# A change to a kernel

A Trainium2 kernel in raw Bass. Each change is traced through the code before it is run; then its result is given, and at the end why.

## The inputs

From the reference program:

~~~python
kernel_name = 'mk_conv_preact_d1_conv_nchw384_r2_1af4f1'
_drawn_inputs = setup_inputs
def setup_inputs(seed: int=0):
    np.random.seed(seed)
    _w = jnp.asarray
    def _rec_inputs():
        import jax
        import jax.numpy as jnp
        _gk = jax.random.key(seed)
        x = -0.0003483 + 1 * jax.random.normal(jax.random.fold_in(_gk, 1), (16, 192, 48, 48), jnp.float32)
        return x
    x = _rec_inputs()
    def _L0_conv_setup():
        import jax, jax.numpy as jnp
        import numpy as np
        EPS = 1e-12
        key = jax.random.key(seed)
        k1, k2, k3 = jax.random.split(key, 3)
        b, c, H, W = (16, 192, 48, 48)
        heads = 8
        x = jax.random.normal(k1, (b, c, H, W), dtype=jnp.float32)
        w_qkv = jax.random.normal(k2, (c, 3 * c), dtype=jnp.float32) / np.sqrt(c)
        temperature = jnp.ones((1, heads, 1, 1), dtype=jnp.float32)
        w_out = jax.random.normal(k3, (c, c), dtype=jnp.float32) / np.sqrt(c)
        b_out = jnp.zeros((c,), dtype=jnp.float32)
        return {'x': x, 'w_qkv': w_qkv, 'temperature': temperature, 'w_out': w_out, 'b_out': b_out}
    _L0_conv_all = _L0_conv_setup()
    _L0_conv_in = {k: v for k, v in _L0_conv_all.items() if k in ('w_qkv', 'temperature', 'w_out', 'b_out')}
    del _L0_conv_all
    return {'x': x, 'L0_conv_w_qkv': _L0_conv_in['w_qkv'], 'L0_conv_temperature': _L0_conv_in['temperature'], 'L0_conv_w_out': _L0_conv_in['w_out'], 'L0_conv_b_out': _L0_conv_in['b_out']}
def setup_inputs(seed=0):
    import zlib
    import numpy as np
    out = dict(_drawn_inputs(seed))
    spreads = {'L0_conv_temperature': (1.0, 0.2), 'L0_conv_b_out': (0.0, 0.1)}
    factors = {}
    for name, (base, spread) in spreads.items():
        noise = np.random.default_rng([zlib.crc32(name.encode()), seed]).standard_normal(out[name].shape)
        drawn = base * np.exp(spread * noise) if base else spread * noise
        out[name] = jnp.asarray(drawn.astype(out[name].dtype))
    for name, factor in factors.items():
        out[name] = (out[name] * factor).astype(out[name].dtype)
    return out
~~~

## The kernel

This version passes the check below. Parts that the changes do not touch are left out, as marked.

~~~python
from contextlib import ExitStack
import numpy as np
import concourse.bass as bass
from concourse import mybir
ALU = mybir.AluOpType
ACT = mybir.ActivationFunctionType
F32 = mybir.dt.float32
F16 = mybir.dt.float16
BF16 = mybir.dt.bfloat16
AX_X = mybir.AxisListType.X
P = 128
HEADS = 8
CG = 6
GN_EPS = 1e-5
NORM_EPS = 1e-12
NX = 3
TOK_RING = 4
RING = 4
LOAD_LAG = 2
AHEAD = 3
XN_RING = 3
GN_COL = 400
X_SCALE = 1 / 8
M_SCALE = 8.0
W_SCALE = 16.0
A_SCALE = 16.0
NORM_FACTOR = W_SCALE * X_SCALE ** 2
LOGIT_FACTOR = NORM_FACTOR / (W_SCALE ** 2 * X_SCALE ** 2)
M_EVAC = M_SCALE / (W_SCALE ** 2 * A_SCALE)
G_C, G_HL, G_B = 192, 256, 448
PE_A = {0: ["flip"], 6: ["v"], 9: ["m"]}
PE_B = {0: ["gram"], 2: ["sums"], 4: ["w0"], 6: ["w1"], 12: ["scores"]}
ACT_A = {0: ["h6"], 2: ["h7"], 4: ["x8"], 6: ["exp", "h8"], 9: ["v"], 12: ["m"]}
ACT_B = ["x0", "t0", "t1", "t2", "h0", 1, 2, 3, 4, 5, "x6", "x7"]
POOL_B = ["power", 0, 1, 2, 3, 4, "norms", 5, 6, 7, 8]
VEC_A = {0: ["soft_in"], 3: ["soft_out"], 7: ["v"], 11: ["m"], 17: ["stats"]}
VEC_B = {0: ["gram"], 2: ["var"], 4: ["z"], 6: ["t0", "t1", "t2"], 12: ["bn", "bn", "bn", "bn", "norms"], 17: ["spread", "bn", "bn"]}
FIRST_PE_A = {14: ["wv"]}
FIRST_PE_B = {0: ["gram", "sums"], 2: ["w0"], 7: ["w1", "scores"]}
FIRST_ACT_A = {1: [6, 7], 2: [8], 3: [9, 10], 4: [11], 5: [12, 13], 6: [14], 7: [15, 16], 8: [17]}
FIRST_ACT_B = [0, 1, "t0", "t1", "t2", 2, 3, 4, 5, "x6", "x7"]
FIRST_POOL_B = ["power", 0, 1, 2, 3, 4, "norms", 5, 6, 7, 8]
FIRST_VEC_A = {17: ["bn"] * 10 + ["wv"] + ["bn"] * 4 + ["stats", "low0", "low1"]}
FIRST_VEC_B = {0: ["var", "gram", "z", "low2", "low3", "t0", "t1"], 1: ["t2", "bn", "bn", "bn", "bn", "low4", "low5", "bn", "bn",
                                                                        "norms", "spread"]}
BN_A = {1: 2, 5: 3, 9: 4, 13: 3}
BN_EARLY = 6
POOL_SECONDS = (3, 5)
LAST_PE_A = {0: ["m"]}
LAST_PE_B = {0: ["gram"], 2: ["w0"], 3: ["w1"], 5: ["scores"], 10: ["flip"], 14: ["v"]}
LAST_ACT_A = {0: ["m"]}
LAST_ACT_B = ["t0", "t1", "t2", "exp", "v"]
LAST_POOL_B = ["norms"]
LAST_VEC_A = {0: ["m"]}
LAST_VEC_B = {0: ["gram"], 2: ["z"], 3: ["t0", "t1", "t2"], 5: ["norms"], 8: ["spread"], 10: ["soft_in"], 12: ["soft_out"],
              15: ["v"]}
SUMS_AT = next(n for n, what in PE_B.items() if "sums" in what)
def preact_attention(nc, x, w_qkv, temperature, w_out, b_out, ident, ident16, groups, headmask, out):
    B, C, H, W = x.shape
    N = H * W
    D = C // HEADS
    C1 = C - P
    PAIRS = B // 2
    SLOTS = N // P
    HC = C // 2
    NH = HEADS // 2
    GROUPS = 3
    GW = N // GROUPS
    BW = GW // 2
    TILE = 3 * N
    OUTS = [(t, g * GW + k * BW) for g in range(GROUPS) for t in (0, 2, 1) for k in (0, 1)]
    NO = len(OUTS)
    CHUNKS = [(t, g) for g in range(GROUPS) for t in (0, 2, 1)]
    NC_ = len(CHUNKS)
    NB = N // BW
    MINIS = [(t, s) for s in range(NB) for t in (0, 2, 1)]
    FIRST = [(t, g) for t in (1, 0, 2) for g in range(GROUPS)]
    BY_POOL = [k for k, (t, s) in enumerate(MINIS) if t == 0 or (t == 2 and s in POOL_SECONDS)]
    BY_VECTOR = [k for k in range(len(MINIS)) if k not in BY_POOL]
    assert (SLOTS + NO) % RING == 0 and NO % RING == SLOTS % RING
    assert C == 192 and GW % P == 0 and SLOTS % 6 == 0 and PAIRS % 2 == 0
    x_d = x.rearrange("b c h w -> b c (h w)")
    o_d = out.rearrange("b c h w -> b c (h w)")
    with ExitStack() as ctx:
        def sb(name, shape, dt=F32):
            return ctx.enter_context(nc.sbuf_tensor(name, shape, dt))
        def sem(name):
            return ctx.enter_context(nc.semaphore(name))
        x_sb = sb("x_sb", [P, NX * TILE])
        h_sb = sb("h_sb", [P, 2, 3, N], F16)
        l_sb = sb("l_sb", [P, 2, 3, N], F16)
        hl = sb("hl", [P, 2, N], F16)
        xn = sb("xn", [P, XN_RING, GW])
        tok = sb("tok", [P, TOK_RING, 2, 384], F16)
        w0 = sb("w0", [P, 3 * C])
        w1 = sb("w1", [P, 3 * C])
        wh0 = sb("wh0", [P, 2 * C], F16)
        wl0 = sb("wl0", [P, 2 * C], F16)
        wh1 = sb("wh1", [P, 2 * C], F16)
        wl1 = sb("wl1", [P, 2 * C], F16)
        wmh = sb("wmh", [P, 2, 2 * C], F16)
        wml = sb("wml", [P, 2, 2 * C], F16)
        wvh = sb("wvh", [HC, 2, C], F16)
        wvl = sb("wvl", [HC, 2, C], F16)
        woh = sb("woh", [HC, 2, C + P], F16)
        wol = sb("wol", [HC, 2, C + P], F16)
        id16 = sb("id16", [P, P], F16)
        grp = sb("grp", [P, 6, P], BF16)
        mask = sb("mask", [HC, HC])
        id32 = sb("id32", [P, P])
        wo = sb("wo", [HC, 2, C])
        minus_half = sb("minus_half", [P, 1])
        bias = sb("bias", [P, 3])
        tmp2 = sb("tmp2", [HC, 2])
        temp4 = sb("temp4", [HC, 4])
        bnst = sb("bnst", [P, 3, NB * 6])
        mv = sb("mv", [P, 3, 2])
        msq = sb("msq", [P, 3])
        parts = sb("parts", [P, 3, 3, 2], BF16)
        res1 = sb("res1", [P, 3, 2])
        res2 = sb("res2", [P, 3, 2])
        gsum = sb("gsum", [P, 3, 2])
        gvar = sb("gvar", [P, 3])
        grs = sb("grs", [P, 3])
        nmean = sb("nmean", [P, 3])
        rb = sb("rb", [P, 2, 2, 3])
        e16 = sb("e16", [P, 2, 320], F16)
        q16 = sb("q16", [P, 2, 2, 256], F16)
        z16 = sb("z16", [P, 2, C], F16)
        tq = sb("tq", [P, 3, 2, 2 * C], F16)
        dg = sb("dg", [HC, 8, HC])
        n8 = sb("n8", [HC, 8])
        r8 = sb("r8", [HC, 8])
        rk = sb("rk", [HC, 4])
        qk_s = sb("qk_s", [HC, 4, HC])
        lg = sb("lg", [HC, 4, HC])
        mx = sb("mx", [HC, 4])
        sm = sb("sm", [HC, 4])
        ax = sb("ax", [HC, 2, 4, NH, D], F16)
        vh = sb("vh", [HC, 2, 2 * C], F16)
        vl = sb("vl", [HC, 2, 2 * C], F16)
        mh0 = sb("mh0", [P, 2, C], F16)
        ml0 = sb("ml0", [P, 2, C], F16)
        mh1 = sb("mh1", [P, 2, C], F16)
        ml1 = sb("ml1", [P, 3, P], F16)
        g_ps = ctx.enter_context(nc.psum_tensor("g_ps", [P, 2, 512], F32))
        s_ps = ctx.enter_context(nc.psum_tensor("s_ps", [P, 2, 512], F32))
        u_ps = ctx.enter_context(nc.psum_tensor("u_ps", [P, RING, 512], F32))
        z_ps = s_ps[:, 1, 0:C].bitcast(F16)
        def slot_ps(j):
            return u_ps[:, j % RING, 0:384].bitcast(F16)
        def slot_words(j):
            return u_ps[:, j % RING, 0:384]
        def block_ps(n):
            return u_ps[:, (SLOTS + n) % RING, 0:BW]
        qk_ps = s_ps[0:HC, :, 0:2 * C].rearrange("p b (j s c) -> p b j s c", j=2, s=2)
        kk_ps = g_ps[0:HC, 0, 0:2 * C].rearrange("p (b j c) -> p b j c", b=2, j=2)
        lz = s_ps[0:HC, 0, 4 * HC:5 * HC].rearrange("p (a d) -> p a d", a=4)
        ez = s_ps[0:HC, 1, 4 * HC:5 * HC].rearrange("p (a d) -> p a d", a=4)
        am = s_ps[0:HC, 1, 0:4 * HC].rearrange("p (a g d) -> p a g d", a=4, g=NH)
        def sums_ps(first):
            return s_ps[:, 1, GN_COL:GN_COL + 18] if first else u_ps[:, (SLOTS + SUMS_AT + 3) % RING, GN_COL:GN_COL + 18]
        c_group = sem("c_group")
        c_wo = sem("c_wo")
        c_in = sem("c_in")
        set_v = sem("set_v")
        fills = sem("fills")
        wv_tr = sem("wv_tr")
        x_in = [[[sem(f"x_in{t}_{g}_{m}") for m in (0, 1)] for g in range(GROUPS)] for t in range(3)]
        stored = [sem(f"stored{t}") for t in range(3)]
        hl_in = [sem(f"hl_in{g}") for g in range(GROUPS)]
        bn_done = sem("bn_done")
        aggr = sem("aggr")
        stat = sem("stat")
        gn_mm = sem("gn_mm")
        gstep = sem("gstep")
        norm = sem("norm")
        h_ok = sem("h_ok")
        xn_ok = sem("xn_ok")
        h0_ok = sem("h0_ok")
        xn0_pool = sem("xn0_pool")
        l0_pool = sem("l0_pool")
        xn0_vec = sem("xn0_vec")
        l0_vec = sem("l0_vec")
        high_ok = sem("high_ok")
        wv_ok = sem("wv_ok")
        l_ok = sem("l_ok")
        tr_mm = sem("tr_mm")
        tok_a = sem("tok_a")
        gram_mm = sem("gram_mm")
        e_ok = sem("e_ok")
        gfull = sem("gfull")
        gh_ok = sem("gh_ok")
        gl_ok = sem("gl_ok")
        z_mm = sem("z_mm")
        z_ok = sem("z_ok")
        t_mm = sem("t_mm")
        th_ok = sem("th_ok")
        tl_ok = sem("tl_ok")
        s_mm = sem("s_mm")
        r8_ok = sem("r8_ok")
        diag = sem("diag")
        qk_ok = sem("qk_ok")
        rk_ok = sem("rk_ok")
        flip_mm = sem("flip_mm")
        var_ok = sem("var_ok")
        grs_ok = sem("grs_ok")
        soft = sem("soft")
        exp_ok = sem("exp_ok")
        attn = sem("attn")
        v_mm = sem("v_mm")
        vh_ok = sem("vh_ok")
        vl_ok = sem("vl_ok")
        m_mm = sem("m_mm")
        mh_ok = sem("mh_ok")
        ml_ok = sem("ml_ok")
        out_mm = sem("out_mm")
        out_ok = sem("out_ok")
        STAT, GVAR, NORM, DIAG, SOFT, ATTN = 6, 4, 2, 3, 5, 6
        def need(eng, s, value):
            if not isinstance(value, int) or value > 0:
                eng.wait_ge(s, value)
        class Chain:
            def __init__(self, eng, s, base, length):
                self.eng, self.s, self.base, self.length, self.n = eng, s, base, length, 0
            def then(self, ins):
                ins.then_inc(self.s, 1)
                self.n += 1
                assert self.n <= self.length
                if self.n < self.length:
                    self.eng.wait_ge(self.s, self.base + self.n)
        def xcol(q, t, c, n):
            return x_sb[:, bass.ds((q % NX) * TILE + t * N + c, n)]
        def for_pairs(eng, step):
            for p in range(-1, PAIRS):
                step(p)
        def hooks(p, first, usual, last, last_step):
            at_end = isinstance(p, int) and p == last_step
            return first if isinstance(p, int) and p < 0 else last if at_end else usual
        block = ctx.enter_context(nc.Block())
        @block.sync
        def _(sp):
            def fixed(v):
                return v if isinstance(v, int) else sp.snap(v)
            def places(q):
                return [[fixed((q % NX) * TILE + t * N + g * GW) for t in range(3)] for g in range(GROUPS)]
            def images(q):
                return [fixed(2 * q + b) for b in (0, 1)]
            def ends(at, image, dram, t, c, n):
                rows = [(slice(0, P), slice(0, P), t // 2)] if t != 1 else \
                    [(slice(C1 * b, C1 * b + C1), slice(P, C), b) for b in (0, 1)]
                return [(x_sb[part, bass.ds(at[t], n)],
                         dram[bass.ds(image[b], 1), chan, c:c + n].rearrange("o c n -> (o c) n")) for part, chan, b in rows]
            def load(at, image, par, t, g):
                for chip, dram in ends(at[g], image, x_d, t, g * GW, GW):
                    sp.dma_start(chip, dram).then_inc(x_in[t][g][par], 16)
            def load_lower(g):
                chip, dram = ends(places(0)[g], images(0), x_d, 1, g * GW, GW)[0]
                sp.dma_start(chip, dram).then_inc(x_in[1][g][0], 16)
            def copy_parts(par, g):
                cols = slice(g * GW, g * GW + GW)
                for b in (0, 1):
                    for i, part in enumerate((h_sb, l_sb)):
                        sp.dma_start(hl[C1 * i:C1 * i + C1, b, cols], part[C1 * b:C1 * b + C1, par, 1, cols]
                                     ).then_inc(hl_in[g], 16)
            def step(p, par, more):
                at, image, done = places(p), images(p), [fixed((p + 1) * NO + 2 * k + 2) for k in range(NC_)]
                image_in = images(p + NX)
                halves = [fixed(p * NC_ + 3 * g + 3) for g in range(GROUPS)]
                landed = [fixed((p * GROUPS + g + 1) * (32 if t == 1 else 16)) for t, g in CHUNKS]
                for k in range(NC_ + LOAD_LAG):
                    if k < NC_:
                        t, g = CHUNKS[k]
                        sp.wait_ge(out_ok, done[k])
                        for chip, dram in ends(at[g], image, o_d, t, g * GW, GW):
                            sp.dma_start(dram, chip).then_inc(stored[t], 16)
                        if t == 1 and not (isinstance(p, int) and p + 1 == PAIRS):
                            sp.wait_ge(l_ok, halves[g])
                            copy_parts(1 - par, g)
                    if more and k >= LOAD_LAG:
                        t, g = CHUNKS[k - LOAD_LAG]
                        sp.wait_ge(stored[t], landed[k - LOAD_LAG])
                        load(at, image_in, 1 - par, t, g)
            for q in range(NX):
                if q == 1:
                    sp.dma_start(grp[:, :, :].rearrange("p a m -> p (a m)"), groups.bitcast(BF16)).then_inc(c_group, 16)
                    sp.dma_start(id16[:, :], ident16).then_inc(c_group, 16)
                    sp.dma_start(id32[:, :], ident).then_inc(c_group, 16)
                if q == 2:
                    sp.dma_start(w0[:, :], w_qkv[0:P, :]).then_inc(c_in, 16)
                    sp.dma_start(w1[0:C1, :], w_qkv[P:C, :]).then_inc(c_in, 16)
                    sp.dma_start(w1[C1:P, :], w_qkv[P:C, :]).then_inc(c_in, 16)
                    sp.dma_start(mask[:, :], headmask).then_inc(c_in, 16)
                    sp.dma_start(wo[:, :, :], w_out.rearrange("(j p) c -> p j c", j=2)).then_inc(c_in, 16)
                    with nc.allow_non_contiguous_dma(reason="biases and temperatures, once"):
                        sp.dma_start(bias[:, 0:1], b_out[0:P].rearrange("(p o) -> p o", o=1)).then_inc(c_in, 16)
                        sp.dma_start(bias[0:C1, 1:2], b_out[P:C].rearrange("(p o) -> p o", o=1)).then_inc(c_in, 16)
                        sp.dma_start(bias[C1:P, 1:2], b_out[P:C].rearrange("(p o) -> p o", o=1)).then_inc(c_in, 16)
                        t_d = temperature.rearrange("a (j g) b c -> (a b c g) j", j=2)
                        for g in range(NH):
                            sp.dma_start(tmp2[g * D:g * D + D, :], t_d[g:g + 1, :].to_broadcast([D, 2])).then_inc(c_in, 16)
                    sp.wait_ge(bn_done, 3)
                for t, g in FIRST if q == 0 else CHUNKS:
                    if q == 0 and t == 1:
                        load_lower(g)
                    else:
                        load(places(q), images(q), q % 2, t, g)
            for g in range(GROUPS):
                sp.wait_ge(l0_vec, sum(k < 6 * g + 6 for k in BY_VECTOR))
                copy_parts(0, g)
            for p in range(PAIRS):
                step(p, p % 2, p + NX < PAIRS)
            for t in range(3):
                sp.wait_ge(stored[t], PAIRS * GROUPS * (32 if t == 1 else 16))
        @block.gpsimd
        def _(pool):
            def first_split():
                pool.wait_ge(norm, NORM)
                for n, k in enumerate(BY_POOL):
                    t, part = MINIS[k]
                    cols, at = slice(part * BW, part * BW + BW), xn[:, n % XN_RING, 0:BW]
                    nc.gpsimd.tensor_scalar(at, xcol(0, t, part * BW, BW), rb[:, 0, 0, t:t + 1], rb[:, 0, 1, t:t + 1],
                                            ALU.mult, ALU.add).then_inc(xn0_pool, 1)
                    pool.wait_ge(xn0_pool, n + 1)
                    pool.wait_ge(h0_ok, k + 1)
                    nc.gpsimd.tensor_tensor(l_sb[:, 0, t, cols], at, h_sb[:, 0, t, cols], ALU.subtract).then_inc(l0_pool, 1)
            def high_constants():
                pool.wait_ge(c_in, 16 * (8 + NH))
                qk = slice(0, 2 * C)
                G = nc.gpsimd
                ch = Chain(pool, high_ok, 0, 8)
                ch.then(G.tensor_scalar(wh0[:, :], w0[:, qk], W_SCALE, None, ALU.mult))
                ch.then(G.tensor_scalar(wh1[:, :], w1[:, qk], W_SCALE, None, ALU.mult))
                for b in (0, 1):
                    r = slice(C1 * b, C1 * b + C1)
                    ch.then(G.tensor_scalar(wmh[r, b, :], w1[r, qk], W_SCALE, None, ALU.mult))
                ch.then(G.tensor_scalar(woh[:, :, 0:C], wo[:, :, :], W_SCALE, None, ALU.mult))
                ch.then(G.tensor_scalar(woh[:, :, C:C + P], wo[:, :, 0:P], W_SCALE, None, ALU.mult))
                ch.then(G.tensor_scalar(temp4[:, 0:2], tmp2[:, :], LOGIT_FACTOR, None, ALU.mult))
                ch.then(G.tensor_scalar(temp4[:, 2:4], tmp2[:, :], LOGIT_FACTOR, None, ALU.mult))
            def split(q, par, cs):
                for c in cs:
                    t, g = CHUNKS[c]
                    cols = slice(g * GW, g * GW + GW)
                    pool.wait_ge(h_ok, (q - 1) * NC_ + c + 1)
                    pool.wait_ge(xn_ok, (q - 1) * NC_ + c + 1)
                    nc.gpsimd.tensor_tensor(l_sb[:, par, t, cols], xn[:, c % XN_RING, :], h_sb[:, par, t, cols],
                                            ALU.subtract).then_inc(l_ok, 1)
            def group_power(q, par):
                pool.wait_ge(var_ok, q + 1)
                nc.gpsimd.tensor_tensor(grs[:, :], gvar[:, :], minus_half[:, :].to_broadcast([P, 3]), ALU.pow
                                        ).then_inc(grs_ok, 1)
                pool.wait_ge(grs_ok, q + 1)
                need(pool, h_ok, (q - 2) * NC_)
                ch = Chain(pool, norm, q * NORM, NORM)
                ch.then(nc.gpsimd.tensor_scalar(rb[:, par, 0, :], grs[:, :], X_SCALE, None, ALU.mult))
                ch.then(nc.gpsimd.tensor_tensor(rb[:, par, 1, :], nmean[:, :], rb[:, par, 0, :], ALU.mult))
            def norm_power(q):
                pool.wait_ge(diag, (q + 1) * DIAG)
                nc.gpsimd.tensor_tensor(r8[:, :], n8[:, :], minus_half[0:HC, :].to_broadcast([HC, 8]), ALU.pow
                                        ).then_inc(r8_ok, 1)
                pool.wait_ge(r8_ok, q + 1)
                pool.wait_ge(high_ok, 8)
                nc.gpsimd.tensor_tensor(rk[:, :], r8[:, 0:4], temp4[:, :], ALU.mult).then_inc(rk_ok, 1)
            def step(p, par=None, half=None):
                first = isinstance(p, int) and p < 0
                par = p % 2 if isinstance(p, int) else par
                if first:
                    group_power(0, 0)
                    first_split()
                    high_constants()
                more, norm_next = (not isinstance(p, int) or p + k < PAIRS for k in (1, 2))
                for what in hooks(p, FIRST_POOL_B, POOL_B, LAST_POOL_B, PAIRS - 2):
                    if isinstance(what, int):
                        if norm_next:
                            split(p + 2, par, [what])
                    elif what == "power":
                        if norm_next:
                            group_power(p + 2, par)
                    elif more:
                        norm_power(p + 1)
            pool.wait_ge(fills, 1)
            for_pairs(pool, step)
        @block.scalar
        def _(act):
            for g in range(GROUPS):
                act.dma_start(x_sb[C1:P, N + g * GW:N + g * GW + GW],
                              x_d[1:2, P:C, g * GW:g * GW + GW].rearrange("o c n -> (o c) n")).then_inc(x_in[1][g][0], 16)
            def chunk_value(q, par, c):
                t, g = CHUNKS[c]
                if c == 0:
                    act.wait_ge(norm, (q + 1) * NORM)
                if q == 1 and c < XN_RING:
                    act.wait_ge(l0_pool, len(BY_POOL))
                need(act, l_ok, (q - 1) * NC_ + c + 1 - XN_RING)
                nc.scalar.activation(xn[:, c % XN_RING, :], xcol(q, t, g * GW, GW), ACT.Identity,
                                     bias=rb[:, par, 1, t:t + 1], scale=rb[:, par, 0, t:t + 1]).then_inc(xn_ok, 1)
            def chunk_high(q, par, c):
                t, g = CHUNKS[c]
                nc.scalar.activation(h_sb[:, par, t, g * GW:g * GW + GW], xcol(q, t, g * GW, GW), ACT.Identity,
                                     bias=rb[:, par, 1, t:t + 1], scale=rb[:, par, 0, t:t + 1]).then_inc(h_ok, 1)
            def first_high(k):
                t, part = MINIS[k]
                cols = slice(part * BW, part * BW + BW)
                nc.scalar.activation(h_sb[:, 0, t, cols], xcol(0, t, part * BW, BW), ACT.Identity,
                                     bias=rb[:, 0, 1, t:t + 1], scale=rb[:, 0, 0, t:t + 1]).then_inc(h0_ok, 1)
            def split(q, par, what):
                t, g = CHUNKS[int(str(what)[-1])]
                if str(what)[0] != "x" and t == 0:
                    need(act, out_mm, (q - 2) * NO + (g + 1) * NO // GROUPS)
                if not isinstance(what, str) or what[0] == "x":
                    chunk_value(q, par, int(str(what)[-1]))
                if not isinstance(what, str) or what[0] == "h":
                    chunk_high(q, par, int(str(what)[-1]))
            def to_tok(q, j):
                act.wait_ge(tr_mm, q * SLOTS + j + 1)
                need(act, gram_mm, q * SLOTS + j + 1 - TOK_RING)
                nc.scalar.copy(tok[:, j % TOK_RING, :, :].rearrange("p b n -> p (b n)").bitcast(F32), slot_words(j)
                               ).then_inc(tok_a, 1)
            def exp(q):
                act.wait_ge(soft, (q + 1) * SOFT)
                nc.scalar.activation(ez[:, :, :], lz[:, :, :], ACT.Exp).then_inc(exp_ok, 1)
            def high_v(q):
                for b in (0, 1):
                    act.wait_ge(v_mm, 2 * q + b + 1)
                    nc.scalar.copy(vh[:, b, :], s_ps[0:HC, b, 0:2 * C]).then_inc(vh_ok, 1)
            def high_m(q):
                act.wait_ge(m_mm, 2 * q + 1)
                nc.scalar.mul(mh0[:, :, :].rearrange("p b c -> p (b c)"), s_ps[:, 0, 0:2 * C], M_EVAC).then_inc(mh_ok, 1)
                act.wait_ge(m_mm, 2 * q + 2)
                for b in (0, 1):
                    for i in (0, 1):
                        ins = nc.scalar.mul(mh1[C1 * i:C1 * i + C1, b, :], s_ps[C1 * b:C1 * b + C1, 1, 0:C], M_EVAC)
                ins.then_inc(mh_ok, 1)
            def small_gram(q):
                act.wait_ge(gram_mm, (q + 1) * SLOTS)
                for b in (0, 1):
                    nc.scalar.copy(e16[:, b, :], g_ps[:, b, G_C:512]).then_inc(e_ok, 1)
            def high_gram(q):
                for b in (0, 1):
                    act.wait_ge(gfull, 2 * q + b + 1)
                    nc.scalar.copy(q16[:, b, 0, :], g_ps[:, b, 0:256]).then_inc(gh_ok, 1)
            def high_t(q, k):
                src = g_ps[:, k, :] if k < 2 else s_ps[:, 0, :]
                act.wait_ge(t_mm, 3 * q + k + 1)
                nc.scalar.copy(tq[:, k, 0, :], src[:, 0:2 * C]).then_inc(th_ok, 1)
            small_steps = {"t0": lambda q: high_t(q, 0), "t1": lambda q: high_t(q, 1), "t2": lambda q: high_t(q, 2),
                           "exp": exp, "v": high_v, "m": high_m}
            def of_chunk(what):
                return isinstance(what, int) or what[0] in "xh"
            def step(p, par=None, half=None):
                first = isinstance(p, int) and p < 0
                loop = not isinstance(p, int)
                par = p % 2 if not loop else par
                gram, small, norm_next = loop or p + 1 < PAIRS, not first, loop or p + 2 < PAIRS
                if first:
                    act.wait_ge(norm, NORM)
                    for k in range(6):
                        first_high(k)
                for j in range(SLOTS):
                    if gram:
                        to_tok(p + 1, j)
                    for what in hooks(p, FIRST_ACT_A, ACT_A, LAST_ACT_A, PAIRS - 1).get(j, ()):
                        if first:
                            first_high(what)
                        elif of_chunk(what):
                            if gram:
                                split(p + 1, 1 - par, what)
                        elif small:
                            small_steps[what](p)
                if gram:
                    small_gram(p + 1)
                    high_gram(p + 1)
                for what in hooks(p, FIRST_ACT_B, ACT_B, LAST_ACT_B, PAIRS - 2):
                    if of_chunk(what):
                        if norm_next:
                            split(p + 2, par, what)
                    elif gram:
                        small_steps[what](p + 1)
            for_pairs(act, step)
        @block.vector
        def _(dve):
            V = nc.vector
            V.memset(minus_half[:, :], -0.5).then_inc(out_ok, NO)
            V.memset(wl1[C1:P, :], 0.0)
            for z in (wmh, wml):
                V.memset(z[C1:P, 0, :], 0.0)
                V.memset(z[0:C1, 1, :], 0.0)
            V.memset(ml1[:, :, :], 0.0).then_inc(fills, 1)
            qk = slice(0, 2 * C)
            def copy_bias():
                dve.wait_ge(c_in, 16 * (8 + NH))
                V.tensor_copy(bias[:, 2:3], bias[:, 0:1])
            def low(dst, src, hi):
                return V.scalar_tensor_tensor(out=dst, in0=src, scalar=W_SCALE, in1=hi, op0=ALU.mult, op1=ALU.subtract)
            def low_constant(n):
                dve.wait_ge(high_ok, 8)
                upper, lower = slice(0, C1), slice(C1, P)
                dst, src, hi = ((wl0[:, :], w0[:, qk], wh0[:, :]), (wl1[upper, :], w1[upper, qk], wh1[upper, :]),
                                (wml[upper, 0, :], w1[upper, qk], wmh[upper, 0, :]),
                                (wml[lower, 1, :], w1[lower, qk], wmh[lower, 1, :]),
                                (wol[:, :, 0:C], wo[:, :, :], woh[:, :, 0:C]),
                                (wol[:, :, C:C + P], wo[:, :, 0:P], woh[:, :, C:C + P]))[n]
                low(dst, src, hi).then_inc(set_v, 1)
            def value_weights():
                dve.wait_ge(wv_tr, 1)
                wv_ps = s_ps[0:HC, 0, 0:2 * C].rearrange("p (j c) -> p j c", j=2)
                V.tensor_scalar(wvh[:, :, :], wv_ps, W_SCALE, None, ALU.mult).then_inc(wv_ok, 1)
                dve.wait_ge(wv_ok, 1)
                low(wvl[:, :, :], wv_ps, wvh[:, :, :]).then_inc(wv_ok, 1)
            def first_value(i):
                t, part = MINIS[BY_VECTOR[i]]
                need(dve, l0_vec, i - 1)
                V.tensor_scalar(s_ps[:, i % 2, 0:BW], xcol(0, t, part * BW, BW), rb[:, 0, 0, t:t + 1], rb[:, 0, 1, t:t + 1],
                                ALU.mult, ALU.add).then_inc(xn0_vec, 1)
            def first_low(i):
                t, part = MINIS[BY_VECTOR[i]]
                cols = slice(part * BW, part * BW + BW)
                dve.wait_ge(xn0_vec, i + 1)
                dve.wait_ge(h0_ok, BY_VECTOR[i] + 1)
                V.tensor_tensor(l_sb[:, 0, t, cols], s_ps[:, i % 2, 0:BW], h_sb[:, 0, t, cols], ALU.subtract
                                ).then_inc(l0_vec, 1)
            def piece(q, k, last=None):
                (t, g), i = CHUNKS[k // 2], k % 2
                if i == 0:
                    dve.wait_ge(x_in[t][g][q % 2], (q // 2 + 1) * (32 if t == 1 else 16))
                part = 2 * g + i
                ins = V.bn_stats(bnst[:, t, 6 * part:6 * part + 6], xcol(q, t, part * BW, BW))
                if last is None and k % NB == NB - 1 or last:
                    ins.then_inc(bn_done, 1)
            def channel_stats(q):
                dve.wait_ge(bn_done, 3 * q + 3)
                V.memset(msq[:, :], 0.0)
                for t in range(3):
                    V.bn_aggr(mv[:, t, :], bnst[:, t, :]).then_inc(aggr, 1)
                dve.wait_ge(aggr, 3 * q + 3)
                ch = Chain(dve, stat, q * STAT, STAT)
                ch.then(V.tensor_tensor(msq[:, :], mv[:, :, 0], mv[:, :, 0], ALU.mult))
                ch.then(V.tensor_tensor(mv[:, :, 1], mv[:, :, 1], msq[:, :], ALU.add))
# ... lines 540 to 543 left out
            def group_variance(q, first):
                dve.wait_ge(gn_mm, q + 1)
                ch = Chain(dve, gstep, q * GVAR, GVAR)
                ch.then(V.tensor_reduce(gsum[:, :, :],
                                        sums_ps(first).rearrange("p (t a s) -> p t s a", t=3, a=3),
                                        AX_X, ALU.add))
                ch.then(V.tensor_scalar(gsum[:, :, :], gsum[:, :, :], 1 / CG, None, ALU.mult))
                ch.then(V.tensor_tensor(gvar[:, :], gsum[:, :, 0], gsum[:, :, 0], ALU.mult))
                ch.then(V.tensor_tensor(gvar[:, :], gsum[:, :, 1], gvar[:, :], ALU.subtract))
                dve.wait_ge(gstep, (q + 1) * GVAR)
                V.tensor_scalar(nmean[:, :], gsum[:, :, 0], -1.0, None, ALU.mult)
                V.tensor_scalar(gvar[:, :], gvar[:, :], GN_EPS, GN_EPS, ALU.add, ALU.max).then_inc(var_ok, 1)
            def norms(q):
                dve.wait_ge(s_mm, q + 1)
                one = id32[0:HC, 0:HC].unsqueeze(1).unsqueeze(1).to_broadcast([HC, 2, 2, HC])
                ch = Chain(dve, diag, q * DIAG, DIAG)
                V.tensor_tensor(dg[:, 4:8, :].rearrange("p (b j) c -> p b j c", b=2), qk_ps[:, :, :, 0, :], one, ALU.mult)
                ch.then(V.tensor_tensor(dg[:, 0:4, :].rearrange("p (b j) c -> p b j c", b=2), kk_ps, one, ALU.mult))
                ch.then(V.tensor_reduce(n8[:, :], dg[:, :, :], AX_X, ALU.add))
                ch.then(V.tensor_scalar(n8[:, :], n8[:, :], NORM_EPS ** 2 * NORM_FACTOR, None, ALU.max))
            def spread(q):
                dve.wait_ge(r8_ok, q + 1)
                V.tensor_tensor(qk_s[:, :, :].rearrange("p (b j) c -> p b j c", b=2), qk_ps[:, :, :, 1, :],
                                r8[:, 4:8].rearrange("p (b j) -> p b j", b=2).unsqueeze(3).to_broadcast([HC, 2, 2, HC]),
                                ALU.mult).then_inc(qk_ok, 1)
            def softmax_in(q):
                dve.wait_ge(flip_mm, q + 1)
                dve.wait_ge(rk_ok, q + 1)
                ch = Chain(dve, soft, q * SOFT, SOFT)
                ch.then(V.tensor_tensor(lg[:, :, :], s_ps[0:HC, 0, 0:4 * HC].rearrange("p (a c) -> p a c", a=4),
                                        mask[:, :].unsqueeze(1).to_broadcast([HC, 4, HC]), ALU.mult))
                ch.then(V.tensor_reduce(lz[:, :, :], lg[:, :, :].rearrange("p a (g d) -> p a d g", g=NH), AX_X, ALU.add))
                ch.then(V.tensor_tensor(lz[:, :, :], lz[:, :, :], rk[:, :].unsqueeze(2).to_broadcast([HC, 4, D]), ALU.mult))
                ch.then(V.tensor_reduce(mx[:, :], lz[:, :, :], AX_X, ALU.max))
                ch.then(V.tensor_tensor(lz[:, :, :], lz[:, :, :], mx[:, :].unsqueeze(2).to_broadcast([HC, 4, D]),
                                        ALU.subtract))
# ... lines 580 to 592 left out
            def low_v(q):
                for b in (0, 1):
                    dve.wait_ge(vh_ok, 2 * q + b + 1)
                    V.tensor_tensor(vl[:, b, :], s_ps[0:HC, b, 0:2 * C], vh[:, b, :], ALU.subtract).then_inc(vl_ok, 1)
            def low_m(q):
                def lowm(dst, src, hi):
                    return V.scalar_tensor_tensor(out=dst, in0=src, scalar=M_EVAC, in1=hi, op0=ALU.mult, op1=ALU.subtract)
                dve.wait_ge(mh_ok, 2 * q + 1)
                lowm(ml0[:, :, :].rearrange("p b c -> p (b c)"), s_ps[:, 0, 0:2 * C],
                     mh0[:, :, :].rearrange("p b c -> p (b c)")).then_inc(ml_ok, 1)
                dve.wait_ge(mh_ok, 2 * q + 2)
                l1 = ml1[:, :, :].rearrange("p t c -> p (t c)")
                lowm(l1[0:C1, 0:C], s_ps[0:C1, 1, 0:C], mh1[0:C1, 0, :])
                lowm(l1[C1:P, C:2 * C], s_ps[C1:P, 1, 0:C], mh1[C1:P, 1, :]).then_inc(ml_ok, 1)
            def low_gram(q):
                for b in (0, 1):
                    dve.wait_ge(gh_ok, 2 * q + b + 1)
                    V.tensor_tensor(q16[:, b, 1, :], g_ps[:, b, 0:256], q16[:, b, 0, :], ALU.subtract
                                    ).then_inc(gl_ok, 1)
            def z_copy(q):
                dve.wait_ge(z_mm, q + 1)
                V.tensor_copy(z16[:, :, :].rearrange("p b c -> p (b c)"), z_ps).then_inc(z_ok, 1)
            def low_t(q, k):
                src = g_ps[:, k, :] if k < 2 else s_ps[:, 0, :]
                dve.wait_ge(th_ok, 3 * q + k + 1)
                V.tensor_tensor(tq[:, k, 1, :], src[:, 0:2 * C], tq[:, k, 0, :], ALU.subtract).then_inc(tl_ok, 1)
            def result(q, n):
                (t, c), w = OUTS[n], BW
                dve.wait_ge(out_mm, q * NO + n + 1)
                xs = xcol(q, t, c, w)
                V.scalar_tensor_tensor(out=xs, in0=block_ps(n), scalar=bias[:, t:t + 1], in1=xs,
                                       op0=ALU.add, op1=ALU.add).then_inc(out_ok, 1)
# ... lines 625 to 627 left out
            def step(p):
                first, gram, small, norm_next = p < 0, p + 1 < PAIRS, p >= 0, p + 2 < PAIRS
                now = [(p + 2, k) for k in range(0 if first else BN_EARLY, 3 * NB)] if norm_next else []
                later = [(p + 3, k) for k in range(BN_EARLY)] if p + 3 < PAIRS else []
                def pieces(todo, count):
                    for _ in range(count if todo else 0):
                        piece(*todo.pop(0))
                def norm_step(what):
                    if what == "var":
                        group_variance(p + 2, first)
                    else:
                        channel_stats(p + 2)
                if first:
                    order = [CHUNKS.index(chunk) * 2 + i for chunk in FIRST for i in (0, 1)]
                    for n, k in enumerate(order):
                        piece(0, k, n % NB == NB - 1)
                    channel_stats(0)
                    group_variance(0, True)
                    pieces(now, 4)
                    dve.wait_ge(norm, NORM)
                    for i in range(0, len(BY_VECTOR), 2):
                        first_value(i)
                        first_value(i + 1)
                        first_low(i)
                        first_low(i + 1)
                    copy_bias()
                for j in range(SLOTS):
                    for what in hooks(p, FIRST_VEC_A, VEC_A, LAST_VEC_A, PAIRS - 1).get(j, ()):
                        if what == "stats":
                            if norm_next:
                                norm_step(what)
                        elif what == "bn":
                            pieces(now, 1)
                        elif what[0:3] == "low":
                            low_constant(int(what[3]))
                        elif what == "wv":
                            value_weights()
                        elif small:
                            small_steps[what](p)
                    pieces(now, 0 if first else BN_A.get(j, 0))
                assert not now
                for n in range(NO):
                    if small:
                        result(p, n)
                    for what in hooks(p, FIRST_VEC_B, VEC_B, LAST_VEC_B, PAIRS - 2).get(n, ()):
                        if what == "var":
                            if norm_next:
                                norm_step(what)
                        elif what == "bn":
                            pieces(later, 1)
                        elif what[0:3] == "low":
                            low_constant(int(what[3]))
                        elif gram:
                            small_steps[what](p + 1)
                assert not later
            for_pairs(dve, step)
        @block.tensor
        def _(pe):
            def mm(dst, lhs, rhs, start, stop=False):
                return nc.tensor.matmul(dst, lhs, rhs, start=start, stop=stop, skip_group_check=True)
            def transpose_wv():
                pe.wait_ge(c_in, 16 * (8 + NH))
                pe.wait_ge(l0_vec, len(BY_VECTOR))
                for j in (0, 1):
                    cols = slice(2 * C + HC * j, 2 * C + HC * j + HC)
                    nc.tensor.transpose(s_ps[0:HC, 0, C * j:C * j + P], w0[:, cols], id32[:, :])
                    last = nc.tensor.transpose(s_ps[0:HC, 0, C * j + P:C * j + C], w1[0:C1, cols], id32[0:C1, 0:C1])
                last.then_inc(wv_tr, 1)
            def group_sums(q, first):
                pe.wait_ge(stat, (q + 1) * STAT)
                if not first:
                    pe.wait_ge(out_ok, (q - 1) * NO + SUMS_AT)
                dst_ps = sums_ps(first)
                for dst, srcs in ((0, ((0, 0), (1, 4))), (1, ((1, 1), (0, 2), (2, 3))), (2, ((2, 0), (1, 5)))):
                    for k, (src, g) in enumerate(srcs):
                        last = mm(dst_ps[:, 6 * dst:6 * dst + 6], grp[:, g, :],
                                  parts[:, :, src, :], k == 0, k == len(srcs) - 1)
                last.then_inc(gn_mm, 1)
            def in_tok(q, j):
                pe.wait_ge(tok_a, q * SLOTS + j + 1)
            def transposes(q, par, j):
                if j < RING:
                    need(pe, out_ok, (q - 1) * NO + NO - RING + j + 1)
                else:
                    in_tok(q, j - RING)
                if q == 0 and j * P % BW == 0:
                    upto = 3 * (j * P // BW) + 3
                    pe.wait_ge(h0_ok, upto)
                    pe.wait_ge(l0_pool, sum(k < upto for k in BY_POOL))
                    pe.wait_ge(l0_vec, sum(k < upto for k in BY_VECTOR))
                elif q > 0 and j * P % GW == 0:
                    pe.wait_ge(h_ok, (q - 1) * NC_ + 3 * (j * P // GW) + 3)
                    pe.wait_ge(l_ok, (q - 1) * NC_ + 3 * (j * P // GW) + 3)
                bank = slot_ps(j).rearrange("p (b n) -> p b n", b=2)
                px = slice(P * j, P * j + P)
# ... lines 723 to 741 left out
                def wide(bank, e, end):
                    mm(bank[:, 0:P], e[:, 128:256], id16[:, :], False)
                    mm(bank[:, 0:P], id16[:, :], e[:, 128:256], False)
                    mm(bank[:, P:C], id16[:, :], e[:, 64:128], False)
                    return mm(bank[:, P:C], id16[:, :], e[:, 256:320], False, end)
                def corner(bank, e, end):
                    mm(bank[0:C1, G_C:G_C + C1], e[C1:P, 0:C1], id16[C1:P, C1:P], False)
                    return mm(bank[0:C1, G_C:G_C + C1], id16[C1:P, C1:P], e[C1:P, 0:C1], False, end)
# ... lines 750 to 753 left out
            def gram_weights(q, ready):
                z = z16
                if q == 0:
                    if not ready:
                        pe.wait_ge(wv_ok, 2)
                        pe.wait_ge(high_ok, 8)
                    pe.wait_ge(set_v, 2 if ready else 1)
                if not ready:
                    pe.wait_ge(gl_ok, 2 * q + 2)
                else:
                    pe.wait_ge(z_ok, q + 1)
                for b in (0, 1):
                    dst = g_ps[:, b, 0:2 * C]
                    hi, lo = (q16[:, b, i, 0:P] for i in (0, 1))
                    if not ready:
                        mm(dst, hi, wh0[:, :], True)
                        mm(dst, hi, wl0[:, :], False)
                        mm(dst, lo, wh0[:, :], False)
                    else:
                        mm(dst, z[:, b, 0:P], wh1[:, :], False)
                        mm(dst, z[:, b, 0:P], wl1[:, :], False, True).then_inc(t_mm, 1)
                if not ready:
                    need(pe, ml_ok, 2 * q)
                for k in (range(3, 5) if ready else range(3)):
# ... lines 778 to 802 left out
                            def cols(w):
                                return w[:, rc] if rc else w.rearrange("p (s c) -> p s c", s=2)[:, :, qc]
# ... lines 805 to 810 left out
            def flip(q):
                pe.wait_ge(qk_ok, q + 1)
                for a in range(4):
                    last = nc.tensor.transpose(s_ps[0:HC, 0, HC * a:HC * a + HC], qk_s[:, a, :], id32[0:HC, 0:HC])
                last.then_inc(flip_mm, 1)
            def attn_values(q):
                pe.wait_ge(attn, (q + 1) * ATTN)
                for b in (0, 1):
                    for j in (0, 1):
                        a_hi, a_lo = (ax[:, i, 2 * b + j, :, :].rearrange("p g d -> p (g d)") for i in (0, 1))
                        dst = s_ps[0:HC, b, C * j:C * j + C]
                        mm(dst, a_hi, wvh[:, j, :], True)
                        mm(dst, a_hi, wvl[:, j, :], False)
                        last = mm(dst, a_lo, wvh[:, j, :], False, True)
                    last.then_inc(v_mm, 1)
            def folded_weights(q):
# ... lines 827 to 837 left out
                for j in (0, 1):
                    for k in range(3):
                        for b in (0, 1):
                            v, wo = ((vh, woh), (vh, wol), (vl, woh))[k]
                            last = mm(s_ps[C1 * b:C1 * b + C1, 1, 0:C], v[:, b, C * j + P:C * j + C],
                                      wo[:, j, P * b:P * b + C], j == 0 and k == 0, j == 1 and k == 2)
                last.then_inc(m_mm, 1)
            def result(q, par, n, sums):
                (t, c), w = OUTS[n], BW
                if n == 0:
                    pe.wait_ge(ml_ok, 2 * q + 2)
                if n >= RING:
                    pe.wait_ge(out_ok, (q + 1) * NO + n - RING + 1)
                elif isinstance(q, int) and q == PAIRS - 1:
                    pe.wait_ge(out_ok, q * NO + NO - RING + (n + SLOTS) % RING + 1)
                if sums:
                    pe.wait_ge(gstep, (q + 2) * GVAR + 1)
                if n % (NO // GROUPS) == 0:
                    pe.wait_ge(hl_in[n // (NO // GROUPS)], (q + 1) * 64)
                dst = block_ps(n)
                h, l = (a[:, par, :, c:c + w] for a in (h_sb, l_sb))
# ... lines 859 to 865 left out
                else:
# ... lines 867 to 869 left out
                    for b in (0, 1):
                        mm(dst[C1 * b:C1 * b + C1, :], mh1[:, b, P - P * b:C - P * b], hl[:, b, c:c + w], not whole_first)
                    for k, (m, a) in enumerate(((mh0, h), (mh0, l), (ml0, h))):
                        for b in (0, 1):
                            last = mm(dst[C1 * b:C1 * b + C1, :], m[:, b, P:C], a[:, 2 * b, :], False,
                                      whole_first and k == 2)
                    if not whole_first:
                        last = mm(dst, ml1[:, 1, :], h[:, 1, :], False, True)
                    last.then_inc(out_mm, 1)
# ... lines 879 to 881 left out
            def step(p, par=None, half=None):
                first = isinstance(p, int) and p < 0
                loop = not isinstance(p, int)
                par = p % 2 if not loop else par
                if first:
                    pe.wait_ge(c_group, 48)
                    group_sums(0, True)
                more, small, norm_next = loop or p + 1 < PAIRS, not first, loop or p + 2 < PAIRS
                if more:
                    for j in range(AHEAD):
                        transposes(p + 1, 1 - par, j)
                for j in range(SLOTS):
                    if more:
                        gram(p + 1, j)
                        if j + AHEAD < SLOTS:
                            transposes(p + 1, 1 - par, j + AHEAD)
                    for what in hooks(p, FIRST_PE_A, PE_A, LAST_PE_A, PAIRS - 1).get(j, ()):
                        if what == "sums":
                            if norm_next:
                                group_sums(p + 2, first)
                        elif what == "wv":
                            transpose_wv()
                        elif small:
                            small_steps[what](p)
                if first:
                    pe.wait_ge(fills, 1)
                for n in range(NO):
                    if small:
                        result(p, par, n, norm_next and n == SUMS_AT + 3)
                    for what in hooks(p, FIRST_PE_B, PE_B, LAST_PE_B, PAIRS - 2).get(n, ()):
                        if what == "sums":
                            if norm_next:
                                group_sums(p + 2, first)
                        elif more:
                            small_steps[what](p + 1)
            for_pairs(pe, step)
def constants():
    C, C1 = 192, 64
    channel = [np.arange(P), P + np.arange(P) % C1, np.arange(P)]
    image = [np.zeros(P, int), np.arange(P) // C1, np.ones(P, int)]
    grp = np.zeros((P, 6, P), np.float32)
    for n, (src, dst) in enumerate(((0, 0), (1, 1), (0, 1), (2, 1), (1, 0), (1, 2))):
        grp[:, n, :] = ((channel[src] // CG)[:, None] == (channel[dst] // CG)[None]) & \
            (image[src][:, None] == image[dst][None])
    head = np.arange(C // 2) // (C // HEADS)
    return {"ident": np.eye(P, dtype=np.float32), "ident16": np.eye(P, dtype=np.float16),
            "groups": (grp.reshape(P, 6 * P).view(np.uint32) >> 16).astype(np.uint16),
            "headmask": (head[:, None] == head[None]).astype(np.float32)}
_INS = ['x', 'L0_conv_w_qkv', 'L0_conv_temperature', 'L0_conv_w_out', 'L0_conv_b_out']
_OUTS = [((16, 192, 48, 48), 'float32')]
def kernel(**inputs):
# ... lines 933 to 940 left out
    for name, a in given.items():
        arrays[f"in_{name}_dram"] = a
        args.append(nc.dram_tensor(f"in_{name}_dram", a.shape, _mybir.dt.from_np(a.dtype), kind="ExternalInput").ap())
    for i, (shape, dtype) in enumerate(_OUTS):
        dt = _mybir.dt.from_np(_np.dtype(dtype))
        args.append(nc.dram_tensor(f"out_{i}_dram", shape, dt, kind="ExternalOutput").ap())
# ... lines 947 to 951 left out
~~~

## The check

Each version is built for the chip and then run in the instruction-level simulator with its race detector on. The run must end, and the outputs must be finite and agree with the reference within bounds. A version can fail by a data race, a semaphore race, a deadlock, NaN or inf, wrong values, a read of memory that it has not written, or a refusal by the build. The simulator fills memory that was never written with NaN and refuses most reads of bytes that still belong to an earlier tile. The race detector takes semaphore waits and drains, with what follows from them, as order. Queue order serves between TensorE's matmuls and transposes, except in the row-tile case below; on another engine it does not order a compute instruction's write after an earlier compute instruction's read, whatever the distance. It also counts as data races, when nothing orders them, two engines on one PSUM bank and 32-partition quadrant, reads included; two matmuls from different row tiles of one tiling mode into one bank and quadrant; and two Pool instructions in which different Q7 cores both read or both write the same 16 partitions, the cores being counted from each operand's start partition. A wait on an engine's compute instruction covers its earlier compute instructions. Most reads of SBUF or PSUM bytes last written under another tensor's name are refused, padding included.

## Change 1, to the kernel above

~~~diff
--- before.py
+++ after.py
@@ -68,9 +68,9 @@
     GW = N // GROUPS
     BW = GW // 2
     TILE = 3 * N
-    OUTS = [(t, g * GW + k * BW) for g in range(GROUPS) for t in (0, 2, 1) for k in (0, 1)]
+    OUTS = [(t, g * GW + k * BW) for g in range(GROUPS) for t in (1, 0, 2) for k in (0, 1)]
     NO = len(OUTS)
-    CHUNKS = [(t, g) for g in range(GROUPS) for t in (0, 2, 1)]
+    CHUNKS = [(t, g) for g in range(GROUPS) for t in (1, 0, 2)]
     NC_ = len(CHUNKS)
     NB = N // BW
     MINIS = [(t, s) for s in range(NB) for t in (0, 2, 1)]
@@ -266,7 +266,7 @@
             def step(p, par, more):
                 at, image, done = places(p), images(p), [fixed((p + 1) * NO + 2 * k + 2) for k in range(NC_)]
                 image_in = images(p + NX)
-                halves = [fixed(p * NC_ + 3 * g + 3) for g in range(GROUPS)]
+                halves = [fixed(p * NC_ + 3 * g + 1) for g in range(GROUPS)]
                 landed = [fixed((p * GROUPS + g + 1) * (32 if t == 1 else 16)) for t, g in CHUNKS]
                 for k in range(NC_ + LOAD_LAG):
                     if k < NC_:
@@ -406,7 +406,7 @@
                                      bias=rb[:, 0, 1, t:t + 1], scale=rb[:, 0, 0, t:t + 1]).then_inc(h0_ok, 1)
             def split(q, par, what):
                 t, g = CHUNKS[int(str(what)[-1])]
-                if str(what)[0] != "x" and t == 0:
+                if str(what)[0] != "x" and t == 1:
                     need(act, out_mm, (q - 2) * NO + (g + 1) * NO // GROUPS)
                 if not isinstance(what, str) or what[0] == "x":
                     chunk_value(q, par, int(str(what)[-1]))
~~~

### Trace

1. Hunks in order.
 - `OUTS`: the tile order inside a group goes from 0,2,1 to 1,0,2. It sets which tile, `x_sb` columns and `u_ps` block each result n uses.
 - `CHUNKS`: same order. It touches `x_in`, `stored`, `xn`, `h_sb`, `l_sb`, and the position of `copy_parts` into `hl`.
 - `halves`: the `l_ok` threshold before `copy_parts` goes from 3g+3 to 3g+1.
 - ACT `split`: the `out_mm` guard before writing `h_sb` moves from t == 0 to t == 1.

2. Numbers: N=2304, GW=768, BW=384, NO=18, NC_=9, PAIRS=8. Group 0 was n=0,1 tile 0; 2,3 tile 2; 4,5 tile 1. It is now n=0,1 tile 1; 2,3 tile 0; 4,5 tile 2. `MINIS` and `FIRST` are unchanged, so the first pair's split and its `h0_ok`, `l0_pool` and `l0_vec` counts stay. `FIRST` entries are all found in the new `CHUNKS`, so `CHUNKS.index` succeeds.

3. `halves`: is 3g+1 enough? For q=p+1, Pool's split of chunk c brings `l_ok` to p*9+c+1. Tile 1 of group g is chunk c=3g, hence p*9+3g+1. For p=0 the thresholds are 1, 4, 7. That split first waits `h_ok` for the same chunk, so both `h_sb` and `l_sb` are ready. The sources of the copy are closed.

4. ACT guard: does every write of `h_sb` still follow the old readers? Chunk 3g is now first in its group and has t == 1. It waits `out_mm >= (q-2)*18 + 6(g+1)`, all results of that group two pairs earlier. Chunks 3g+1 and 3g+2 follow on ACT's queue behind that wait. PE waits `hl_in` before those results, so the DMA's old reads of `h_sb` and `l_sb` are also behind it. Pool's `l_sb` writes follow through `h_ok`. Closed.

5. Loads: for pair p chunk k, SP waits `out_ok` at (p+1)*18+2k+2, stores, and after a lag of two chunks waits `stored[t]` before loading. At p=0, k=2 it has waited for 24 and reloads chunk 0. `landed` takes 32 for t=1 and 16 otherwise, computed from the new `CHUNKS`. `piece` uses the same list and the same 32/16 rule. The early pieces at n=12 need chunks 0 and 1, loaded at k=2 and k=3, after 6 and 8 results. No cycle is seen. The last pair skips the copy and loads nothing.

6. The `hl` copy: does it still follow all reads of the old `hl`? `hl` is `[P, 2, N]`, with no parity dimension. SP runs `if t == 1 ...: sp.wait_ge(l_ok, halves[g])` then `copy_parts(1 - par, g)`, which writes `hl[..., cols]` for pair p+1. At p=0, g=0 this is now k=0, behind `out_ok >= 20`: the initial NO=18 plus results 0 and 1. Before, it was k=2, behind 24, which covered all six results of the group. For g=1 it is now behind 26 instead of 30; for g=2, 32 instead of 36.

7. Who reads `hl` in n=2..5? The operands for tiles 0 and 2 are in left-out lines, so their exact form is not claimed. The printed lines bear on it: PE waits `hl_in[...]` at n%6 == 0, which in the passing order was a tile 0 result. `high_m` writes all C columns of `mh1` for each image, with the channel 128..191 weights repeated on rows 0-63 and 64-127, matching `hl`'s high rows and low rows. The printed tile 1 branch uses only 64 columns per image, `mh1[:, b, P - P * b:C - P * b]`. The other 128 columns serve outputs 0..127, which must also contract channels 128..191. Tiles 0 and 2 therefore almost certainly multiply `mh1` with `hl` over the group's columns.

8. Can another wait order those reads before the DMA? `l_ok >= 1` comes from Pool's split of pair 1, prepared in step -1, before pair 0's results; it orders nothing against n=2..5. `stored` is reached only at k=2, after this copy. `out_ok=20` covers matmuls through n=1 only. PE issues n=2 without waiting for SP: its next `hl_in` wait is at n=6, for group 1. So the `hl` DMA write and the PE reads of n=2..5 are unordered, and pair 1's values may land under pair 0's results. A middle trip, p=3, g=1, has the same gap: `out_ok >= 80` covers n=7, while n=8..11 still read. p=7 has no copy.

9. Remaining places: `group_sums` for n=5's bank waits `out_ok` for two results, covering n=1, the bank's previous block; this is independent of tile. `RING` waits count n only. PE's `hl_in` at n=0 precedes the new tile 1 read. These close. `whole_first` is set in left-out lines and is not judged.

10. Forecast: the lost protection of single-buffered `hl` is the one fault, present from pair 0 group 0 on every schedule. The race detector should report the write after read between SP's DMA and TensorE before any value comparison. Wrong values would be the consequence; the doubt is only the left-out tile 0/2 operands.

Verdict before the run: it fails with a data race (chance of passing: 4 in 100).

### Result

The version failed with a data race.

~~~text
RaceCondition: Single-core race (core 0)
WRITE(hl) without proper synchronization with prior op READ(hl) which is PE instruction #611, but this WRITE is only synchronized with PE instructions through #608. The current op is SDMA packets on HWDGE queue of SP (qSPDynamicHW) engines 0,1,2,3,4,5,6,7,8,9,10,11,12,13,14,15 (#62 on engine 0).
Prior Instruction I-3664 :  PE Matmult out=[dt.float32@u_ps_set:[[2048, 128], [1, 384]]] in=[dt.float16@hl_set:[[4608, 128], [1, 384]], dt.float16@mh1_set:[[384, 128], [1, 128]]] start_tensor_calc=False stop_tensor_calc=False tile_size=(128, 128) tile_position=(0, 0) 
Current Instruction I-120 :  SP DMACopy wait:S[l_ok]>=1 out=[dt.float16@hl_set:[[4608, 64], [1, 768]]] in=[dt.float16@h_sb_set+9216:[[13824, 64], [1, 768]]] queue=qSPDynamicHW mode=Copy oob_is_err=True cce_op=AluOpType.bypass single_packet=False ant_dge_precooked=False  update:S[hl_in0]+=16
~~~

## Trying a fix

Steps 6 to 8 found this: PE #611 reads `hl` with `mh1` after #608, the last one that SP's copy covers. The copy into `hl` has to wait for all six results of its group. Keying it to tile 2, now last, supplies `done[3g+2]`.

~~~diff
--- before.py
+++ after.py
@@ -275,5 +275,5 @@
                         for chip, dram in ends(at[g], image, o_d, t, g * GW, GW):
                             sp.dma_start(dram, chip).then_inc(stored[t], 16)
-                        if t == 1 and not (isinstance(p, int) and p + 1 == PAIRS):
+                        if t == 2 and not (isinstance(p, int) and p + 1 == PAIRS):
                             sp.wait_ge(l_ok, halves[g])
                             copy_parts(1 - par, g)
~~~

At p=0 the three copies now follow `out_ok` 24, 30 and 36, past every read of their group. Thresholds 1, 4 and 7 on `l_ok` still cover tile 1's source. Loads keep their lag, and the `hl_in` counts and copy positions match the passing version, so no new cycle is seen. The doubt is the left-out lines of PE's `result`, such as `whole_first`, which may depend on tile order. Chance of passing: 89 in 100.

The patched version passed the check.

The run confirms that the copy keyed to tile 2 passes with the new tile order and the shorter `halves`; the patched version was not run on a chip. It cures the fault, giving up the early copy beside the group's later results. The doubt before that run about `whole_first` rested on left-out lines, and the run showed no fault there.

## Why change 1 failed

A refill of a buffer without a parity dimension has to follow the last reader of the old contents, not only the readiness of its source. In the kernel before the change, the copy's trigger was the group's last chunk, so the wait on `out_ok` for the store also covered every read of `hl` in that group. The rule comes from the code and the message. The Trainium skill's overview calls unsynchronised access by independent engines a real hazard, so on a chip pair 1's values could enter pair 0's results (not run).

The trace in hindsight. The forecast was right. Step 6 decided it, with step 8 excluding other orderings. Step 7 rested on left-out lines, "almost certainly multiply `mh1` with `hl`"; the message's 128-column matmul on `hl` and `mh1` confirms it for tile 0, while tile 2 stays likely. Steps 3, 4, 5 and 9 closed the shorter `halves`, the moved ACT guard, the loads and the sums bank; the patched version keeps all four and passes, which supports them in the simulator. Step 1 is wrong on one point that the forecast did not use: `block_ps(n)` picks the `u_ps` block by n alone, so the order of `OUTS` does not set it. The run showed no second fault.

To carry over. When the order of work inside a group changes, recount every refill whose trigger is one member of that group (here `t == 1`), and check that the waits before it still cover the last reader of the bytes it overwrites and not only the readiness of its source.
